# Moving the stacking of the rotary and content operand parts from direct SBUF copies to a route through internal DRAM buffers

A Trainium2 kernel in raw Bass, reviewed for correctness before it was run.

## The reference

~~~python
import numpy as np
import jax
import jax.numpy as jnp
def _softmax(x, axis=-1):
    return jax.nn.softmax(x, axis=axis)
def _gelu(x):
    return jax.nn.gelu(x, approximate=True)
def _silu(x):
    return jax.nn.silu(x)
def _sigmoid(x):
    return jax.nn.sigmoid(x)
def _layernorm(x, axis=-1, eps=1e-05):
    m = jnp.mean(x, axis=axis, keepdims=True)
    v = jnp.var(x, axis=axis, keepdims=True)
    return (x - m) / jnp.sqrt(v + eps)
def _scatter_add(tgt, idx, src, axis=0):
    return tgt.at[idx].add(src)
def _segment_sum(src, seg, n):
    return jax.ops.segment_sum(src, seg, n)
kernel_name = 'mk_hybrid_d1_jaxref_r4_7b079f'
def setup_inputs(seed: int=0):
    np.random.seed(seed)
    _w = jnp.asarray
    def _L0_attn_a_setup():
        import math
        import jax, jax.numpy as jnp
        import numpy as np
        N_HEAD = 16
        N_EMBD = 256
        HEAD_DIM = N_EMBD // N_HEAD
        SHARED = 16
        PRIV = HEAD_DIM - SHARED
        B, T = (4, 512)
        STD = 0.02
        key = jax.random.key(seed)
        ks = jax.random.split(key, 6)
        x = jax.random.normal(ks[0], (B, T, N_EMBD), dtype=jnp.float32)
        W_share = jax.random.normal(ks[1], (N_EMBD, SHARED), dtype=jnp.float32) * STD
        Wq = jax.random.normal(ks[2], (N_EMBD, N_HEAD * PRIV), dtype=jnp.float32) * STD
        Wk = jax.random.normal(ks[3], (N_EMBD, N_HEAD * PRIV), dtype=jnp.float32) * STD
        Wv = jax.random.normal(ks[4], (N_EMBD, N_EMBD), dtype=jnp.float32) * STD
        Wo = jax.random.normal(ks[5], (N_EMBD, N_EMBD), dtype=jnp.float32) * STD
        return {'hidden_states': x, 'W_share': W_share, 'b_share': jnp.zeros((SHARED,), jnp.float32), 'Wq': Wq, 'bq': jnp.zeros((N_HEAD * PRIV,), jnp.float32), 'Wk': Wk, 'bk': jnp.zeros((N_HEAD * PRIV,), jnp.float32), 'Wv': Wv, 'bv': jnp.zeros((N_EMBD,), jnp.float32), 'Wo': Wo, 'bo': jnp.zeros((N_EMBD,), jnp.float32)}
    _L0_attn_a_in = _L0_attn_a_setup()
    def _L0_attn_b_setup():
        import jax, jax.numpy as jnp
        import numpy as np
        N_EMBD = 256
        N_HEAD = 16
        HEAD_DIM = N_EMBD // N_HEAD
        KV_RANK = 64
        Q_RANK = 128
        ROPE_DIM = 32
        B, T = (2, 512)
        EPS = 1e-06
        def _rope_tables(T, dim):
            inv_freq = 1.0 / 10000.0 ** (np.arange(0, dim, 2, dtype=np.float32) / dim)
            t = np.arange(T, dtype=np.float32)
            freqs = np.outer(t, inv_freq)
            emb = np.concatenate([freqs, freqs], -1)
            return (jnp.asarray(np.cos(emb)), jnp.asarray(np.sin(emb)))
        def _apply_rope(x, cos, sin):
            d2 = x.shape[-1] // 2
            x1, x2 = (x[..., :d2], x[..., d2:])
            rot = jnp.concatenate([-x2, x1], axis=-1)
            return x * cos[None, None, :, :] + rot * sin[None, None, :, :]
        key = jax.random.key(seed)
        ks = jax.random.split(key, 10)
        def w(k, fan_in, fan_out):
            return jax.random.normal(k, (fan_in, fan_out), dtype=jnp.float32) * fan_in ** (-0.5)
        return {'x': jax.random.normal(ks[0], (B, T, N_EMBD), dtype=jnp.float32), 'W_kv': w(ks[1], N_EMBD, KV_RANK), 'g_kv': jnp.ones((KV_RANK,), dtype=jnp.float32), 'W_kdec': w(ks[2], KV_RANK, N_HEAD * HEAD_DIM), 'W_vdec': w(ks[3], KV_RANK, N_HEAD * HEAD_DIM), 'W_q': w(ks[4], N_EMBD, Q_RANK), 'W_qdec': w(ks[5], Q_RANK, N_HEAD * HEAD_DIM), 'W_krope': w(ks[6], N_EMBD, N_HEAD * ROPE_DIM), 'W_qrope': w(ks[7], Q_RANK, N_HEAD * ROPE_DIM), 'W_o': w(ks[8], N_HEAD * HEAD_DIM, N_EMBD)}
    _L0_attn_b_in = _L0_attn_b_setup()
    def _L0_ffn_setup():
        import jax, jax.numpy as jnp
        import numpy as np
        BLOCK = 16
        _GRID = jnp.array([0.0, 0.5, 1.0, 1.5, 2.0, 3.0, 4.0, 6.0], dtype=jnp.float32)
        _MID = jnp.array([0.25, 0.75, 1.25, 1.75, 2.5, 3.5, 5.0], dtype=jnp.float32)
        def fp4_quant_dequant(x):
            shape = x.shape
            xb = x.reshape(shape[:-1] + (shape[-1] // BLOCK, BLOCK))
            scale = jnp.max(jnp.abs(xb), axis=-1, keepdims=True) / 6.0
            scale = jnp.maximum(scale, jnp.float32(1e-12))
            xn = xb / scale
            idx = jnp.searchsorted(_MID, jnp.abs(xn))
            q = _GRID[idx] * jnp.sign(xn) * scale
            return q.reshape(shape)
        def fp4_linear(x, w):
            xq = fp4_quant_dequant(x)
            wq = fp4_quant_dequant(w)
            return jnp.einsum('bsk,nk->bsn', xq, wq)
        key = jax.random.key(seed)
        k1, k2, k3, k4 = jax.random.split(key, 4)
        H, I = (256, 704)
        x = jax.random.normal(k1, (4, 1024, H), dtype=jnp.float32)
        w_gate = jax.random.normal(k2, (I, H), dtype=jnp.float32) * 0.02
        w_up = jax.random.normal(k3, (I, H), dtype=jnp.float32) * 0.02
        w_down = jax.random.normal(k4, (H, I), dtype=jnp.float32) * 0.02
        return {'x': x, 'w_gate': w_gate, 'w_up': w_up, 'w_down': w_down}
    _L0_ffn_in = _L0_ffn_setup()
    _d = {'L0_attn_a_hidden_states': _L0_attn_a_in['hidden_states'], 'L0_attn_a_W_share': _L0_attn_a_in['W_share'], 'L0_attn_a_b_share': _L0_attn_a_in['b_share'], 'L0_attn_a_Wq': _L0_attn_a_in['Wq'], 'L0_attn_a_bq': _L0_attn_a_in['bq'], 'L0_attn_a_Wk': _L0_attn_a_in['Wk'], 'L0_attn_a_bk': _L0_attn_a_in['bk'], 'L0_attn_a_Wv': _L0_attn_a_in['Wv'], 'L0_attn_a_bv': _L0_attn_a_in['bv'], 'L0_attn_a_Wo': _L0_attn_a_in['Wo'], 'L0_attn_a_bo': _L0_attn_a_in['bo'], 'L0_attn_b_W_kv': _L0_attn_b_in['W_kv'], 'L0_attn_b_g_kv': _L0_attn_b_in['g_kv'], 'L0_attn_b_W_kdec': _L0_attn_b_in['W_kdec'], 'L0_attn_b_W_vdec': _L0_attn_b_in['W_vdec'], 'L0_attn_b_W_q': _L0_attn_b_in['W_q'], 'L0_attn_b_W_qdec': _L0_attn_b_in['W_qdec'], 'L0_attn_b_W_krope': _L0_attn_b_in['W_krope'], 'L0_attn_b_W_qrope': _L0_attn_b_in['W_qrope'], 'L0_attn_b_W_o': _L0_attn_b_in['W_o'], 'L0_ffn_w_gate': _L0_ffn_in['w_gate'], 'L0_ffn_w_up': _L0_ffn_in['w_up'], 'L0_ffn_w_down': _L0_ffn_in['w_down']}
    _x0 = _d['L0_attn_a_hidden_states']
    _d['L0_attn_a_hidden_states'] = jax.random.normal(jax.random.fold_in(jax.random.key(seed), 1), (8, 1024, 256), dtype=_x0.dtype)
    del _x0
    return _d
def reference(L0_attn_a_hidden_states, L0_attn_a_W_share, L0_attn_a_b_share, L0_attn_a_Wq, L0_attn_a_bq, L0_attn_a_Wk, L0_attn_a_bk, L0_attn_a_Wv, L0_attn_a_bv, L0_attn_a_Wo, L0_attn_a_bo, L0_attn_b_W_kv, L0_attn_b_g_kv, L0_attn_b_W_kdec, L0_attn_b_W_vdec, L0_attn_b_W_q, L0_attn_b_W_qdec, L0_attn_b_W_krope, L0_attn_b_W_qrope, L0_attn_b_W_o, L0_ffn_w_gate, L0_ffn_w_up, L0_ffn_w_down):
    def _L0_attn_a_ref(hidden_states, W_share, b_share, Wq, bq, Wk, bk, Wv, bv, Wo, bo):
        import math
        import jax, jax.numpy as jnp
        import numpy as np
        N_HEAD = 16
        N_EMBD = 256
        HEAD_DIM = N_EMBD // N_HEAD
        SHARED = 16
        PRIV = HEAD_DIM - SHARED
        B, T = (4, 512)
        STD = 0.02
        x = hidden_states
        Bt, Tt, C = x.shape
        share = x @ W_share + b_share
        share_h = jnp.broadcast_to(share[:, None, :, :], (Bt, N_HEAD, Tt, SHARED))
        q_priv = (x @ Wq + bq).reshape(Bt, Tt, N_HEAD, PRIV).transpose(0, 2, 1, 3)
        k_priv = (x @ Wk + bk).reshape(Bt, Tt, N_HEAD, PRIV).transpose(0, 2, 1, 3)
        q = jnp.concatenate([share_h, q_priv], axis=-1)
        k = jnp.concatenate([share_h, k_priv], axis=-1)
        v = (x @ Wv + bv).reshape(Bt, Tt, N_HEAD, HEAD_DIM).transpose(0, 2, 1, 3)
        scale = 1.0 / math.sqrt(HEAD_DIM)
        att = jnp.einsum('bhqd,bhkd->bhqk', q, k) * scale
        causal = jnp.tril(jnp.ones((Tt, Tt), dtype=bool))
        att = jnp.where(causal[None, None, :, :], att, -jnp.inf)
        att = jax.nn.softmax(att, axis=-1)
        y = jnp.einsum('bhqk,bhkd->bhqd', att, v)
        y = y.transpose(0, 2, 1, 3).reshape(Bt, Tt, C)
        y = y @ Wo + bo
        return y
    def _L0_attn_b_ref(x, W_kv, g_kv, W_kdec, W_vdec, W_q, W_qdec, W_krope, W_qrope, W_o):
        import jax, jax.numpy as jnp
        import numpy as np
        N_EMBD = 256
        N_HEAD = 16
        HEAD_DIM = N_EMBD // N_HEAD
        KV_RANK = 64
        Q_RANK = 128
        ROPE_DIM = 32
        B, T = (2, 512)
        EPS = 1e-06
        def _rope_tables(T, dim):
            inv_freq = 1.0 / 10000.0 ** (np.arange(0, dim, 2, dtype=np.float32) / dim)
            t = np.arange(T, dtype=np.float32)
            freqs = np.outer(t, inv_freq)
            emb = np.concatenate([freqs, freqs], -1)
            return (jnp.asarray(np.cos(emb)), jnp.asarray(np.sin(emb)))
        def _apply_rope(x, cos, sin):
            d2 = x.shape[-1] // 2
            x1, x2 = (x[..., :d2], x[..., d2:])
            rot = jnp.concatenate([-x2, x1], axis=-1)
            return x * cos[None, None, :, :] + rot * sin[None, None, :, :]
        Bx, Tx, C = x.shape
        kv_c = x @ W_kv
        kv_c = kv_c * jax.lax.rsqrt(jnp.mean(kv_c * kv_c, axis=-1, keepdims=True) + EPS) * g_kv
        q_c = x @ W_q
        def heads(y, d):
            return y.reshape(Bx, Tx, N_HEAD, d).transpose(0, 2, 1, 3)
        k_content = heads(kv_c @ W_kdec, HEAD_DIM)
        v = heads(kv_c @ W_vdec, HEAD_DIM)
        q_content = heads(q_c @ W_qdec, HEAD_DIM)
        k_rope = heads(x @ W_krope, ROPE_DIM)
        q_rope = heads(q_c @ W_qrope, ROPE_DIM)
        cos, sin = _rope_tables(Tx, ROPE_DIM)
        q_rope = _apply_rope(q_rope, cos, sin)
        k_rope = _apply_rope(k_rope, cos, sin)
        q = jnp.concatenate([q_content, q_rope], axis=-1)
        k = jnp.concatenate([k_content, k_rope], axis=-1)
        scale = 1.0 / jnp.sqrt(jnp.float32(q.shape[-1]))
        scores = jnp.einsum('bhqd,bhkd->bhqk', q, k) * scale
        causal = jnp.tril(jnp.ones((Tx, Tx), dtype=bool))
        scores = jnp.where(causal[None, None], scores, jnp.float32(-jnp.inf))
        attn = jax.nn.softmax(scores, axis=-1)
        out = jnp.einsum('bhqk,bhkd->bhqd', attn, v)
        out = out.transpose(0, 2, 1, 3).reshape(Bx, Tx, N_HEAD * HEAD_DIM)
        return out @ W_o
    def _L0_ffn_ref(x, w_gate, w_up, w_down):
        import jax, jax.numpy as jnp
        import numpy as np
        BLOCK = 16
        _GRID = jnp.array([0.0, 0.5, 1.0, 1.5, 2.0, 3.0, 4.0, 6.0], dtype=jnp.float32)
        _MID = jnp.array([0.25, 0.75, 1.25, 1.75, 2.5, 3.5, 5.0], dtype=jnp.float32)
        def fp4_quant_dequant(x):
            shape = x.shape
            xb = x.reshape(shape[:-1] + (shape[-1] // BLOCK, BLOCK))
            scale = jnp.max(jnp.abs(xb), axis=-1, keepdims=True) / 6.0
            scale = jnp.maximum(scale, jnp.float32(1e-12))
            xn = xb / scale
            idx = jnp.searchsorted(_MID, jnp.abs(xn))
            q = _GRID[idx] * jnp.sign(xn) * scale
            return q.reshape(shape)
        def fp4_linear(x, w):
            xq = fp4_quant_dequant(x)
            wq = fp4_quant_dequant(w)
            return jnp.einsum('bsk,nk->bsn', xq, wq)
        gate = fp4_linear(x, w_gate)
        y = fp4_linear(x, w_up)
        h = jax.nn.silu(gate) * y
        return fp4_linear(h, w_down)
    x = L0_attn_a_hidden_states
    x = x + _L0_attn_a_ref(_layernorm(x, axis=-1), L0_attn_a_W_share, L0_attn_a_b_share, L0_attn_a_Wq, L0_attn_a_bq, L0_attn_a_Wk, L0_attn_a_bk, L0_attn_a_Wv, L0_attn_a_bv, L0_attn_a_Wo, L0_attn_a_bo)
    x = x + _L0_ffn_ref(_layernorm(x, axis=-1), L0_ffn_w_gate, L0_ffn_w_up, L0_ffn_w_down)
    x = x + _L0_attn_b_ref(_layernorm(x, axis=-1), L0_attn_b_W_kv, L0_attn_b_g_kv, L0_attn_b_W_kdec, L0_attn_b_W_vdec, L0_attn_b_W_q, L0_attn_b_W_qdec, L0_attn_b_W_krope, L0_attn_b_W_qrope, L0_attn_b_W_o)
    x = x + _L0_ffn_ref(_layernorm(x, axis=-1), L0_ffn_w_gate, L0_ffn_w_up, L0_ffn_w_down)
    return x
_drawn_inputs = setup_inputs
def setup_inputs(seed=0):
    import zlib
    import numpy as np
    out = dict(_drawn_inputs(seed))
    spreads = {'L0_attn_a_b_share': (0.0, 0.8),
     'L0_attn_a_bv': (0.0, 0.1),
     'L0_attn_a_bo': (0.0, 0.1),
     'L0_attn_b_g_kv': (1.0, 0.2)}
    factors = {'L0_attn_a_W_share': 8.0, 'L0_attn_a_Wv': 3.889}
    for name, (base, spread) in spreads.items():
        noise = np.random.default_rng([zlib.crc32(name.encode()), seed]).standard_normal(out[name].shape)
        drawn = base * np.exp(spread * noise) if base else spread * noise
        out[name] = jnp.asarray(drawn.astype(out[name].dtype))
    for name, factor in factors.items():
        out[name] = (out[name] * factor).astype(out[name].dtype)
    return out
~~~

## The kernel before

This version passed the check below.

Parts that the change does not touch are left out, as marked.

~~~python
import numpy as np
from contextlib import ExitStack
import concourse.bass as bass
from concourse import mybir
from concourse.alu_op_type import AluOpType as ALU
F32 = mybir.dt.float32
F16 = mybir.dt.float16
BF16 = mybir.dt.bfloat16
I32 = mybir.dt.int32
ACT = mybir.ActivationFunctionType
AX = mybir.AxisListType
P = 128
NB, T, C = 8, 1024, 256
NT = T // P
KC = C // P
DS = 16
H, DH, DR = 16, 16, 32
G = 4
RKV, RQ = 64, 128
HID = 704
HH = HID // 2
BLK = 16
HCH = ((0, 128), (128, 128), (256, 96))
STACK_DMAS = 40
EPS_LN, EPS_RMS = 1e-5, 1e-6
SCALE_A = 1.0 / np.sqrt(DS)
SCALE_B = 1.0 / np.sqrt(DH + DR)
MASKED = -1e30
MAGIC = 1.5 * 2 ** 22
EXPONENT = 0x7F800000
TOP_BITS = -32768
RSQRT_SEED = float(0x5F3759DF)
X_UP, W_UP = 2.0 ** 6, 2.0 ** 8
DOWN = 1.0 / (X_UP * W_UP)
M_CHUNKS = [(qt, c) for qt in range(NT) for c in range(qt // 4 + 1)]
E_CHUNKS = [(kt, c) for kt in range(NT) for c in range(kt // 4, 2)]
NCH = len(E_CHUNKS)
def m_range(qt, c):
    return 512 * c, min(512 * (c + 1), P * (qt + 1)), c == qt // 4
def e_range(kt, c):
    return max(512 * c, P * kt), 512 * (c + 1), c == kt // 4
class Chain:
    def __init__(self, eng, sem):
        self.eng, self.sem, self.n = eng, sem, 0
    def go(self, ins):
        self.n += 1
        ins.then_inc(self.sem, 1)
    def wait(self):
        self.eng.wait_ge(self.sem, self.n)
    def step(self, ins):
        self.go(ins)
        self.wait()
def side_by_side(*programs):
    heads = [[next(p, None), p] for p in programs]
    while any(h[0] is not None for h in heads):
        first = min((h for h in heads if h[0] is not None), key=lambda h: h[0])
        yield first[0]
        first[0] = next(first[1], None)
def one_after_another(*programs):
    last = 0.0
    for p in programs:
        for t in p:
            assert t >= last - 1e-6, (p, t, last)
            last = t
            yield t
M_LAG, X_LAG, N_LAG, E_LAG, CAUSAL_LAG = 1.9, 1.0, 1.5, 0.6, 1.0
GU_AT, TANH_AT, HT_AT, HTC_AT, DOWN_AT, ADD_AT = -0.55, -0.3, 1.7, 1.8, 1.05, 1.5
WT_START, WT_STEP = 20.0, 1.3
GU_LENGTH, DOWN_LENGTH = 0.15, 0.2
XU_FIRST, XV_FIRST = 3, 8
MOST_STRETCH = 1.2
LAST_STRETCH = 0.8
T_LENGTH = {"M": 0.8, "N": 2.5, "E": 0.9, "X": 0.5, "O": 1.5}
STRETCH = {"out_b": 0.7, "project": 1.0, "ff": 4.0, "latents": 1.0, "att_a": 0.75}
E_ALONE, E_LAST = 32, 4
def group_steps(g):
    n_e = n_x = G * NCH
    steps = [("M", i) for i in range(n_x if g == 0 else 0)] + [("N", 0)]
    x = 0
    for i in range(n_e):
        steps.append(("E", i))
        while g < 3 and x < n_x and x * (n_e - E_ALONE - E_LAST) < n_x * (i + 1 - E_ALONE):
            steps.append(("X", x))
            x += 1
    steps += [("O", 0), ("O", 1)]
    times = [sum(T_LENGTH[kind] for kind, _ in steps[:u]) for u in range(len(steps) + 1)]
    return steps, times
T_STEPS, T_TIMES = zip(*(group_steps(g) for g in range(4)))
def ff_times(tiles, first):
    ev, n = [], 2 * len(tiles)
    at = {}
    if first:
        pair = [1.7, 2.7]
        k0 = 4.2
        ev += [(0.0, "moments", 0), (1.15, "norm", 0)]
    else:
        k0 = 0.8
    t = k0
# ... lines 99 to 114 left out
def build(nc, x, wsh, bsh, wv, bv, wo, bo, wkv, gkv, wkd, wvd, wq, wqd, wkr, wqr, wob, wg, wu, wd,
          cosT, sinT, delta8, sel4, y):
    ctx = ExitStack()
    with ctx:
        def sb(name, shape, dt=F32):
            return ctx.enter_context(nc.sbuf_tensor(name, shape, dt))
        def sem(name):
            return ctx.enter_context(nc.semaphore(name))
        WGU = [sb(n, [P, KC, 2 * HID], F16) for n in ("WGU_hi", "WGU_lo")]
        WD = [sb(n, [P, 6, C], F16) for n in ("WD_hi", "WD_lo")]
        WSH = sb("WSH", [P, KC, P])
        WV = sb("WV", [P, KC, C])
        WO = sb("WO", [P, KC, C])
        WKV = sb("WKV", [P, KC, RKV])
        WQ = sb("WQ", [P, KC, RQ])
        WKD = sb("WKD", [P, C])
        WVD = sb("WVD", [P, C])
        WQD = sb("WQD", [P, C])
        WKR = sb("WKR", [P, KC, 4, P])
        WKX = sb("WKX", [P, KC, 4, P])
        WQR = sb("WQR", [P, 4, P])
        WQX = sb("WQX", [P, 4, P])
        WOB = sb("WOB", [P, KC, C])
        COS = sb("COS", [P, T])
        SIN = sb("SIN", [P, T])
        BV = sb("BV", [P, C])
        BO = sb("BO", [P, C])
        BSH = sb("BSH", [P, 1])
        BSA = sb("BSA", [P, 1])
        GKV = sb("GKV", [P, 1])
        IDF = sb("IDF", [P, P])
        IDB = sb("IDB", [P, P], BF16)
        IDH = sb("IDH", [P, P], F16)
        TRI = sb("TRI", [P, P], BF16)
        DELTA = sb("DELTA", [32, 8])
        SEL = sb("SEL", [32, 4])
        XU = sb("XU", [P, NT, C])
        XV = sb("XV", [P, NT, C])
        XN = sb("XN", [P, NT, C])
        XT2 = sb("XT2", [P, 2, KC * 256])
        XTB = sb("XTB", [P, KC, T])
        QC = sb("QC", [P, T])
        KVT = sb("KVT", [P, T])
        AO = sb("AO", [P, NT, C])
        QX = sb("QX", [P, T], F16)
        KX = sb("KX", [P, G, T], F16)
        CLQ = sb("CLQ", [RKV, T], F16)
        CHK = sb("CHK", [RKV, T], F16)
        VB = sb("VB", [P, 2, NT, G, 32])
        HQ = sb("HQ", [P, 2, 2, 384], F16)
        ST6 = sb("ST6", [P, NT, 6])
        MV = sb("MV", [P, NT, 2])
        S8 = sb("S8", [P, 10, NT])
        NM = sb("NM", [P, G, NT])
        NM2 = sb("NM2", [P, G, 4])
        NMA = sb("NMA", [P, 2, NT])
        RD = sb("RD", [P, 2, 4, G])
        RDA = sb("RDA", [P, NT])
        BMX = sb("BMX", [P, 2, 5, 32])
        BMH = sb("BMH", [P, 2, 5, HH // BLK])
        YTS = XT2[:, 0, :].rearrange("p (b n) -> p b n", b=2)
        BIG = sb("BIG", [P, 12288])
        QS = [BIG[:, 4096 * i:4096 * i + 2048].bitcast(F16).rearrange("p (s t) -> p s t", s=G) for i in range(2)]
        KS = [BIG[:, 4096 * i + 2048:4096 * i + 4096].bitcast(F16).rearrange("p (s t) -> p s t", s=G)
              for i in range(2)]
        PT = BIG[:, 8192:12288].rearrange("p (b s t) -> p b s t", b=2, s=G)
        OTB = BIG[:, 8192:9216]
        RAWG, RAWD = BIG[:, 0:11 * C], BIG[:, 11 * C:11 * C + 2 * HID]
        SC = sb("SC", [P, 6920])
        SHA, SHB = SC[:, 0:512].bitcast(F16), SC[:, 512:1024].bitcast(F16)
        VA = SC[:, 1536:1536 + NT * 257].rearrange("p (t n) -> p t n", t=NT)
        YA = SC[:, 3592:3848]
        XNF = XN[:, :, :].rearrange("p t n -> p (t n)")
        PA_AT = []
        for kt, c in E_CHUNKS:
            q0, q1, _ = e_range(kt, c)
            PA_AT.append((q0, q1))
        PA1, PA2 = XNF, SC[:, 4224:4224 + 2688]
        def pa(n):
            kt = E_CHUNKS[n][0]
            at = sum(T - P * k for k in range(kt)) + PA_AT[n][0] - P * kt
            w = PA_AT[n][1] - PA_AT[n][0]
            return PA1[:, at:at + w] if kt < 2 else PA2[:, at - 1920:at - 1920 + w]
        Q1, Q2 = SC[:, 0:512], SC[:, 512:1024]
        XQ = SC[:, 1024:2048].bitcast(F16)
        XQP = SC[:, 2048:4096].bitcast(F16).rearrange("p (h n) -> p h n", h=2)
        TH = SC[:, 4096:4096 + HH]
        HA = SC[:, 4448:4448 + HH]
        HB = SC[:, 4800:4800 + HH]
        H1 = SC[:, 5152:5152 + HH]
        H2 = SC[:, 5504:5504 + HH]
        HV = SC[:, 5856:5856 + 176].bitcast(F16)
        HQT = SC[:, 6144:6912].bitcast(F16).rearrange("p (b n) -> p b n", b=2)
        SQ = SC[:, 0:512]
        KVN = SC[:, 512:1024].rearrange("p (t n) -> p t n", t=NT)
        RT = SC[:, 0:2048].rearrange("p (b n) -> p b n", b=4)
        RHI = [SC[:, 3848 + 1024 * i:4360 + 1024 * i].bitcast(F16) for i in range(2)]
        RLO = [SC[:, 4360 + 1024 * i:4872 + 1024 * i].bitcast(F16) for i in range(2)]
        CHI = [SC[:, 5896:6408].bitcast(F16), CHK[:, :]]
        CLO = [CLQ[:, :], SC[:, 6408:6920].bitcast(F16)]
        PS = ctx.enter_context(nc.psum_tensor("PS", [P, 8, 512], F32))
        B5, B6, B7 = PS[:, 5, :], PS[:, 6, :], PS[:, 7, :]
        B7H = B7.bitcast(F16)
        arrived = sem("arrived")
        released = [sem("released_0"), sem("released_1")]
        phase_sems = []
        def psem(name):
            phase_sems.append(sem(name))
            return phase_sems[-1]
        zeroed = psem("zeroed")
        consts = psem("consts")
        loaded = psem("loaded")
        stored = psem("stored")
        moved = psem("moved")
        vec_chain = psem("vec_chain")
        pool_chain = psem("pool_chain")
        w_quant = psem("w_quant")
        w_psum = psem("w_psum")
        w_high = psem("w_high")
        w_copied = psem("w_copied")
        moments_ready = psem("moments_ready")
        xn_ready = psem("xn_ready")
        xt_psum = psem("xt_psum")
        xt_ready = psem("xt_ready")
        sh_psum = psem("sh_psum")
        sh_ready = psem("sh_ready")
        shlo_ready = psem("shlo_ready")
        va_psum = psem("va_psum")
        va_ready = psem("va_ready")
        ones_ready = psem("ones_ready")
        bias_added = psem("bias_added")
        am_psum = psem("am_psum")
        am_done = psem("am_done")
        anm_ready = psem("anm_ready")
        anm_psum = psem("anm_psum")
        amrow_ready = psem("amrow_ready")
        ae_psum = psem("ae_psum")
        ae_done = psem("ae_done")
        acausal_done = psem("acausal_done")
        apv_psum = psem("apv_psum")
        ya_ready = psem("ya_ready")
        yt_psum = psem("yt_psum")
        yt_ready = psem("yt_ready")
        o_psum = psem("o_psum")
        o_added = psem("o_added")
        xq_ready = psem("xq_ready")
        x_rounded = psem("x_rounded")
        xq_parts = psem("xq_parts")
        gu_psum = psem("gu_psum")
        tanh_ready = psem("tanh_ready")
        h_ready = psem("h_ready")
        hq_ready = psem("hq_ready")
        h_rounded = psem("h_rounded")
        hq_parts = psem("hq_parts")
        ht_psum = psem("ht_psum")
        hqt_ready = psem("hqt_ready")
        d_psum = psem("d_psum")
        d_added = psem("d_added")
        kv_psum = psem("kv_psum")
        sq_ready = psem("sq_ready")
        kvn_ready = psem("kvn_ready")
        kvt_psum = psem("kvt_psum")
        kvt_ready = psem("kvt_ready")
        qc_psum = psem("qc_psum")
        qc_ready = psem("qc_ready")
        vb_psum = psem("vb_psum")
        vb_ready = psem("vb_ready")
        pj_psum = psem("pj_psum")
        rope_parts = psem("rope_parts")
        rope_ready = psem("rope_ready")
        hi_ready = psem("hi_ready")
        lo_ready = psem("lo_ready")
        rlo_ready = psem("rlo_ready")
        stacked = psem("stacked")
        extras_in = psem("extras_in")
        m_psum = psem("m_psum")
        m_done = psem("m_done")
        nm_ready = psem("nm_ready")
        nm_psum = psem("nm_psum")
        mrow_ready = psem("mrow_ready")
        e_psum = psem("e_psum")
        e_done = psem("e_done")
        causal_done = psem("causal_done")
        pv_done = psem("pv_done")
        ot_ready = psem("ot_ready")
        ot_psum = psem("ot_psum")
        ao_ready = psem("ao_ready")
        block = ctx.enter_context(nc.Block())
        FIRST_SEM, LAST_SEM = phase_sems[0].num, phase_sems[-1].num
        assert [s.num for s in phase_sems] == list(range(FIRST_SEM, LAST_SEM + 1))
        def phase_end(eng, p):
            eng.drain().then_inc(arrived, 1)
            eng.wait_ge(released[p % 2], 1)
            eng.drain()
        def weight_tiles(n):
            src = PS[:, n % 2, 0:C]
            if n < 11:
                cols = slice(n * P, (n + 1) * P)
                return WGU[0][:, :, cols], WGU[1][:, :, cols], src.rearrange("p (k n) -> p k n", k=KC)
            m = HCH[(n - 11) % 3][1]
            return WD[0][0:m, n - 11, :], WD[1][0:m, n - 11, :], src[0:m, :]
        def spread(ap, nb):
            return ap.unsqueeze(2).broadcast_to([P, nb, BLK])
        def blocks(ap):
            return ap.rearrange("p (b j) -> p b j", j=BLK)
        def ring(u, kind):
            return PS[:, u % (5 if kind == "M" else 3), :]
        def maxima_done(g, kind, i):
            return i + 1 + (G * NCH if kind == "X" and g == 0 else 0)
        OUT_B, LATENTS, ATT_A = ("out_b", (), 10.5), ("latents", (), 24.0), ("att_a", (), 62.0)
        XU_PARTS, XV_PARTS = [(tuple(range(n)), tuple(range(n, NT))) for n in (XU_FIRST, XV_FIRST)]
        def project_group(g, beside=True):
            return ("project", (g, beside), 14.5)
        def feed_forward(*args):
            return ("ff", args, ff_times(*args[1:])[1])
        def tasks(n, old, new):
            if n == 0:
                return ([OUT_B] if old else []) + [project_group(1)] + \
                    ([feed_forward(XV, XV_PARTS[0], True)] if old else [])
            if n == 1:
                return ([feed_forward(XV, XV_PARTS[1], False)] if old and XV_PARTS[1] else []) + [project_group(2)] + ([ATT_A] if new else [])
            if n == 2:
                return [project_group(3)] + ([feed_forward(XU, XU_PARTS[0], True)] if new else [])
            return [feed_forward(XU, XU_PARTS[1], False), LATENTS, project_group(0)] if new else []
        def run_phase(eng, p, group, todo, library):
            if "begin" in library:
                library["begin"]()
            stretch = 1.0
            if isinstance(group, int) and todo:
                stretch = T_TIMES[group][-1] / sum(STRETCH[task] * length for task, _, length in todo)
                stretch = min(stretch * (LAST_STRETCH if group == 3 else 1.0), MOST_STRETCH)
            side, t0, before = [], 0.0, None
            for name, args, length in todo:
                if name in library:
                    side.append(library[name](*args, t0, stretch * STRETCH[name], before))
                t0 += stretch * STRETCH[name] * length
                before = (name, args)
            main = []
            if isinstance(group, int) and "attend" in library:
                main = [library["attend"](group, any(n == "out_b" for n, *_ in todo))]
            elif group == "weights" and "weights" in library:
                main = [library["weights"]()]
            for _ in side_by_side(*main, one_after_another(*side)):
                pass
            phase_end(eng, p)
        def whole_program(eng, library, prologue):
            prologue()
            phase_end(eng, 0)
            run_phase(eng, 1, "weights", [ATT_A], library)
            run_phase(eng, 2, None, [feed_forward(XU, range(NT), True)], library)
            run_phase(eng, 3, None, [LATENTS, project_group(0, False)], library)
            for n in range(4):
                run_phase(eng, 4 + n, n, tasks(n, False, True), library)
            with eng.Fori(1, NB - 1):
                for n in range(4):
                    run_phase(eng, 8 + n, n, tasks(n, True, True), library)
            for n in range(4):
                run_phase(eng, 12 + n, n, tasks(n, True, False), library)
            run_phase(eng, 16, None, [OUT_B, feed_forward(XV, range(NT), True)], library)
        @block.sync
        def _(sp):
            def close(p):
                sp.wait_ge(arrived, 4)
                sp.sem_clear(range(FIRST_SEM, LAST_SEM + 1))
                sp.sem_clear(arrived)
                sp.sem_clear(released[(p + 1) % 2])
                sp.drain().then_inc(released[p % 2], 1)
            n_load = [0]
            def load(dst, src):
                n_load[0] += 1
                sp.dma_start(dst, src).then_inc(loaded, 16)
            def load_x(b):
                sp.dma_start(XU[:, :, :], x[bass.ds(b, 1), :, :].rearrange("a (t p) c -> p (a t) c", p=P))\
                  .then_inc(loaded, 16)
            def store_y(b):
                sp.dma_start(y[bass.ds(b, 1), :, :].rearrange("a (t p) c -> p (a t) c", p=P), XV[:, :, :])\
                  .then_inc(stored, 16)
                sp.wait_ge(stored, 16)
            def extras():
                sp.dma_start(QX[32:96, :], CLQ[:, :]).then_inc(extras_in, 16)
                for s in range(G):
                    sp.dma_start(KX[32 + 16 * s:48 + 16 * s, s, :],
                                 CHK[16 * s:16 * s + 16, :]).then_inc(extras_in, 16)
            def stack(g):
                n = 0
                for side, dst in ((0, QS[g % 2]), (1, KS[g % 2])):
                    sp.wait_ge(rlo_ready, 2 * (side + 1))
                    for j, part in enumerate((RHI, RHI, RLO) if side == 0 else (RHI, RLO, RHI)):
                        for s in range(G):
                            sp.dma_start(dst[32 * j:32 * j + 32, s, :],
                                         part[side][32 * s:32 * s + 32, :]).then_inc(stacked, 16)
                            n += 1
                    sp.wait_ge(lo_ready, 2 * (side + 1))
                    for s in range(G):
                        for j, part in enumerate((CHI, CHI) if side == 0 else (CHI, CLO)):
                            sp.dma_start(dst[96 + 16 * j:112 + 16 * j, s, :],
                                         part[side][16 * s:16 * s + 16, :]).then_inc(stacked, 16)
                            n += 1
                assert n == STACK_DMAS, n
                sp.wait_ge(stacked, 16 * STACK_DMAS)
            def group_phase(p, n, old, new, b):
                extras()
                if n == 1:
                    if old:
                        if XV_PARTS[1]:
                            sp.wait_ge(d_added, len(XV_PARTS[1]))
                        store_y(b - 1)
                    sp.dma_start(XV[:, :, :], XU[:, :, :]).then_inc(moved, 16)
                    sp.wait_ge(moved, 16)
                    if new:
                        load_x(b + 1)
                if n < 3 or new:
                    stack((n + 1) % 4)
                sp.wait_ge(extras_in, 16 * 5)
                close(p)
            sp.wait_ge(zeroed, 6)
            kpn = "(k p) n -> p k n"
            raw = RAWG.rearrange("p (c n) -> p c n", n=C)
            load(raw[:, 0:5, :], wg[0:640, :].rearrange("(c p) n -> p c n", p=P))
            load(raw[0:64, 5, :], wg[640:704, :])
            load(raw[64:128, 5, :], wu[0:64, :])
            load(raw[:, 6:11, :], wu[64:704, :].rearrange("(c p) n -> p c n", p=P))
            load(RAWD.rearrange("p (c n) -> p c n", n=HID), wd.rearrange("(c p) n -> p c n", p=P))
            for block in (1, 2, 3):
                load(WSH[:, :, 32 * block:32 * block + DS], wsh.rearrange(kpn, p=P))
                for dst in (BSH, BSA):
                    load(dst[32 * block:32 * block + DS, :], bsh.rearrange("(p a) -> p a", a=1))
            for dst, src in ((WV, wv), (WO, wo), (WKV, wkv), (WQ, wq), (WOB, wob)):
                load(dst[:, :, :], src.rearrange(kpn, p=P))
            load(WKD[0:RKV, :], wkd)
            load(WVD[0:RKV, :], wvd)
            load(WQD[:, :], wqd)
            load(WKR[:, :, :, :].rearrange("p k w n -> p k (w n)"), wkr.rearrange(kpn, p=P))
            load(WQR[:, :, :].rearrange("p w n -> p (w n)"), wqr)
            load(COS[:, :], cosT)
            load(SIN[:, :], sinT)
            load(BV[:, :], bv.rearrange("(a n) -> a n", a=1).broadcast_to([P, C]))
            load(BO[:, :], bo.rearrange("(a n) -> a n", a=1).broadcast_to([P, C]))
            load(GKV[0:RKV, :], gkv.rearrange("(p a) -> p a", a=1))
            load(DELTA[:, :], delta8)
            load(SEL[:, :], sel4)
            assert n_load[0] == LOADS - 1, n_load
            load_x(0)
            sp.wait_ge(loaded, 16 * LOADS)
            close(0)
            close(1)
            close(2)
            stack(0)
            close(3)
            for n in range(4):
                group_phase(4 + n, n, False, True, 0)
            with sp.Fori(1, NB - 1) as b:
                for n in range(4):
                    group_phase(8 + n, n, True, True, b)
            for n in range(4):
                group_phase(12 + n, n, True, False, NB - 1)
            close(16)
            store_y(NB - 1)
        @block.gpsimd
        def _(pool):
# ... lines 475 to 494 left out
            def attend(g, _):
                for u, (kind, i) in enumerate(T_STEPS[g]):
                    if kind == "E" and i % G == G - 1:
                        ch = i // G
# ... lines 499 to 505 left out
            def att_a(t0, k, before):
# ... lines 507 to 509 left out
                po.tensor_tensor(XU[:, :, :], XU[:, :, :], BO[:, :].unsqueeze(1).broadcast_to([P, NT, C]),
                                 ALU.add).then_inc(bias_added, 1)
                for n, (kt, c) in enumerate(E_CHUNKS):
                    if e_range(kt, c)[2]:
                        yield t0 + (30.4 + 0.9 * n) * k
# ... lines 515 to 518 left out
            def project(g, beside, t0, k, before):
                for n in range(4):
                    side, cols = n // 2, slice(512 * (n % 2), 512 * (n % 2) + 512)
                    yield t0 + (2.8 * n + 2.5) * k
                    pool.wait_ge(rope_parts, 2 * n + 2)
# ... lines 524 to 526 left out
                    pool.wait_ge(hi_ready, 2 * n + 1)
                    po.tensor_tensor(RLO[side][:, cols], RT[:, 2 * (n % 2), :], RHI[side][:, cols],
                                     ALU.subtract).then_inc(rlo_ready, 1)
            def ff(xb, tiles, first, t0, k, before):
# ... lines 531 to 555 left out
        def _(pe):
# ... lines 557 to 579 left out
            def attend(g, _):
                def free(u):
                    back = 5 if T_STEPS[g][u][0] == "M" else 3
                    if u < back:
                        return
# ... lines 585 to 591 left out
                def values(n):
                    kt, c = E_CHUNKS[n]
                    q0, q1, diagonal = e_range(kt, c)
                    if diagonal:
                        pe.wait_ge(causal_done, kt + 1)
                    else:
                        pe.wait_ge(e_done, G * (n + 1))
                    for s in range(G):
# ... lines 600 to 602 left out
                    last.then_inc(pv_done, 1)
                for u, (t, (kind, i)) in enumerate(zip(T_TIMES[g], T_STEPS[g])):
                    yield t
                    if kind == "O" and i == 0:
# ... lines 607 to 609 left out
                    if kind in ("M", "X"):
                        if kind == "X" and i == 0:
                            pe.wait_ge(stacked, 16 * STACK_DMAS)
                        q, kk = (QS[(g + (kind == "X")) % 2], KS[(g + (kind == "X")) % 2])
                        s, (qt, c) = i // NCH, M_CHUNKS[i % NCH]
# ... lines 615 to 625 left out
                    elif kind == "E":
# ... lines 627 to 636 left out
                        if s == G - 1 and n >= 1:
                            values(n - 1)
                    else:
                        pe.wait_ge(ot_ready, i + 1)
                        for j in range(4):
# ... lines 642 to 663 left out
            def att_a(t0, kf, before):
# ... lines 665 to 711 left out
                yield from side_by_side(transposes(), products())
                for i, (qt, c) in enumerate(M_CHUNKS):
                    yield t0 + (15.6 + 0.9 * i) * kf
                    o = PS[:, 5 + i % 2, :]
# ... lines 716 to 728 left out
                tr(B7[0:8, 0:P], NMA[:, 0, :], IDF[:, :]).then_inc(anm_psum, 1)
                for n, (kt, c) in enumerate(E_CHUNKS):
                    yield t0 + (29.5 + 0.9 * n) * kf
                    o = PS[:, 5 + n % 2, :]
# ... lines 733 to 773 left out
            def ff_rest(xb, tiles, first, t0, kf, before):
# ... lines 775 to 778 left out
                for t, kind, i in ff_times(tiles, first)[0]:
# ... lines 780 to 793 left out
                    elif kind == "ht":
# ... lines 795 to 801 left out
                        used7.append((hqt_ready, i + 1))
                    else:
                        take7()
                        n_mm = 0
# ... lines 806 to 845 left out
            def project(g, beside, t0, kf, before):
# ... lines 847 to 851 left out
                for u in range(8):
                    yield t0 + (1 + 1.4 * u) * kf
                    side, c, rope = u // 4, (u % 4) // 2, u % 2 == 0
                    cols = slice(512 * c, 512 * c + 512)
                    if u == 0:
                        pe.wait_ge(vb_ready, 1)
                    if rope:
                        if u >= 2:
                            pe.wait_ge(rope_parts, u)
                        if side == 0:
                            mm(B5, WQR[:, g, :], QC[:, cols], start=True, stop=True)
                            yield t0 + (1.3 + 1.4 * u) * kf
                            last = mm(B6, WQX[:, g, :], QC[:, cols], start=True, stop=True)
                        else:
                            for w, o in ((WKR, B5), (WKX, B6)):
                                if o is B6:
                                    yield t0 + (1.4 + 1.4 * u) * kf
                                for k in range(KC):
                                    last = mm(o, w[:, k, g, :], XTB[:, k, cols], start=(k == 0), stop=(k == KC - 1))
                    else:
                        if u >= 3:
                            pe.wait_ge(lo_ready, u // 2)
                        w, latent = (WQD, QC) if side == 0 else (WKD, KVT)
                        last = mm(B7[0:64, :], w[:, 64 * g:64 * g + 64], latent[:, cols], start=True, stop=True)
                    last.then_inc(pj_psum, 1)
# ... lines 877 to 899 left out
        def _(act):
# ... lines 901 to 907 left out
            def attend(g, _):
                for u, (t, (kind, i)) in enumerate(zip(T_TIMES[g], T_STEPS[g])):
                    if kind == "E":
                        yield t + E_LAG
# ... lines 912 to 934 left out
            def att_a(t0, k, before):
# ... lines 936 to 946 left out
                def shared():
                    for p in range(4):
                        yield t0 + (8.2 + 2 * p) * k
                        act.wait_ge(sh_psum, p + 1)
                        for dst, bias in ((SHA, BSA), (SHB, BSH)):
                            ac.activation(dst[:, 256 * p:256 * p + 256], B5[:, 0:256], ACT.Identity,
                                          bias=bias[:, 0:1]).then_inc(sh_ready, 1)
                yield from side_by_side(transposed(), shared())
                for n, (kt, c) in enumerate(E_CHUNKS):
                    yield t0 + (29.9 + 0.9 * n) * k
                    q0, q1, _ = e_range(kt, c)
                    act.wait_ge(ae_psum, n + 1)
                    if n == 0 and before:
                        act.wait_ge(stacked, 16 * STACK_DMAS)
                    ac.activation(pa(n), PS[:, 5 + n % 2, 0:q1 - q0], ACT.Exp, scale=SCALE_A).then_inc(ae_done, 1)
                for qt in range(NT):
# ... lines 963 to 968 left out
            def ff(xb, tiles, first, t0, k, before):
                for t, kind, i in ff_times(tiles, first)[0]:
# ... lines 971 to 980 left out
                    elif kind == "tanh":
                        yield t0 + k * t
                        act.wait_ge(gu_psum, i + 1)
                        if i == 0 and before and before[0] == "project":
                            act.wait_ge(stacked, 16 * STACK_DMAS)
                        ac.activation(TH, B5[:, 0:HH], ACT.Tanh, scale=0.5 * DOWN).then_inc(tanh_ready, 1)
                    elif kind == "htcopy":
# ... lines 988 to 1012 left out
            def project(g, beside, t0, k, before):
# ... lines 1014 to 1017 left out
                for u in range(8):
                    side, c, rope = u // 4, (u % 4) // 2, u % 2 == 0
                    cols = slice(512 * c, 512 * c + 512)
                    yield t0 + (1 + 1.4 * u + (2.2 if rope else 1.2)) * k
                    if rope:
                        act.wait_ge(rope_ready, u // 2 + 1)
                        ac.activation(RHI[side][:, cols], RT[:, 2 * (u // 2 % 2), :], ACT.Copy).then_inc(hi_ready, 1)
                    else:
                        act.wait_ge(pj_psum, u + 1)
                        if beside:
                            act.wait_ge(extras_in, 16 * 5)
                        ac.activation(CHI[side][0:64, cols], B7[0:64, :], ACT.Copy).then_inc(hi_ready, 1)
            whole_program(act, {"attend": attend, "att_a": att_a, "out_b": out_b, "ff": ff, "latents": latents,
                                "project": project, "weights": weights}, lambda: None)
        @block.vector
        def _(dve):
# ... lines 1034 to 1100 left out
            def weights():
                for src, nb, t0 in ((RAWG, 11 * C // BLK, 0.0), (RAWD, 2 * HID // BLK, 0.6 * WT_START)):
# ... lines 1103 to 1109 left out
                    ve.tensor_tensor(blocks(src), blocks(t2), spread(bm[:, 1, :], nb), ALU.mult).then_inc(w_quant, 1)
                    dve.wait_ge(w_quant, 1 if nb == 11 * C // BLK else 2)
                for n in range(17):
                    yield WT_START + (n + 1.0) * WT_STEP
# ... lines 1114 to 1116 left out
            def attend(g, after_out):
                for u, (t, (kind, i)) in enumerate(zip(T_TIMES[g], T_STEPS[g])):
                    o = ring(u, kind)
                    if kind == "E":
                        continue
                    yield t + {"M": M_LAG, "N": N_LAG - 0.2, "X": X_LAG, "O": 0.5}[kind]
                    if kind in ("M", "X"):
                        s, (qt, c) = i // NCH, M_CHUNKS[i % NCH]
                        k0, k1, _ = m_range(qt, c)
                        dve.wait_ge(m_psum, maxima_done(g, kind, i))
                        out = NM[:, s, qt:qt + 1] if c == 0 else NM2[:, s, qt - 4:qt - 3]
                        ve.tensor_reduce(out, o[:, 0:k1 - k0], AX.X, ALU.max, negate=True).then_inc(m_done, 1)
                    elif kind == "N":
# ... lines 1130 to 1148 left out
            def att_a(t0, k, before):
# ... lines 1150 to 1153 left out
                for p in range(4):
                    yield t0 + (8.4 + 2 * p) * k
                    cols = slice(256 * p, 256 * p + 256)
                    for n, (dst, hi, block) in enumerate(((SHA, SHB, 1), (SHB, SHB, 2))):
                        rows = slice(32 * block, 32 * block + 32)
                        dve.wait_ge(sh_ready, 2 * p + 2)
                        ve.scalar_tensor_tensor(dst[rows, cols], B5[rows, 0:256], BSH[rows, 0:1], hi[rows, cols],
                                                ALU.add, ALU.subtract).then_inc(shlo_ready, 1)
                    dve.wait_ge(va_psum, p + 1)
                    ve.tensor_tensor(VA[:, 2 * p:2 * p + 2, 0:C], B6.rearrange("p (t n) -> p t n", t=2),
                                     BV[:, :].unsqueeze(1).broadcast_to([P, 2, C]), ALU.add).then_inc(va_ready, 1)
                for i, (qt, c) in enumerate(M_CHUNKS):
                    yield t0 + (16.0 + 0.9 * i) * k
                    dve.wait_ge(am_psum, i + 1)
# ... lines 1168 to 1258 left out
            def project(g, beside, t0, k, before):
# ... lines 1260 to 1271 left out
                def content_low():
                    for n in range(4):
                        side, cols = n // 2, slice(512 * (n % 2), 512 * (n % 2) + 512)
                        yield t0 + (2.8 * n + 4.3) * k
                        dve.wait_ge(hi_ready, 2 * n + 2)
                        ve.tensor_tensor(CLO[side][0:64, cols], B7[0:64, :], CHI[side][0:64, cols],
                                         ALU.subtract).then_inc(lo_ready, 1)
                yield from side_by_side(ropes(), content_low())
# ... lines 1280 to 1283 left out
LOADS = 32
A_, B_, F_ = "L0_attn_a_", "L0_attn_b_", "L0_ffn_"
ORDER = [A_ + "hidden_states", A_ + "W_share", A_ + "b_share", A_ + "Wv", A_ + "bv", A_ + "Wo", A_ + "bo",
         B_ + "W_kv", B_ + "g_kv", B_ + "W_kdec", B_ + "W_vdec", B_ + "W_q", B_ + "W_qdec",
         B_ + "W_krope", B_ + "W_qrope", B_ + "W_o", F_ + "w_gate", F_ + "w_up", F_ + "w_down"]
def tables():
# ... lines 1290 to 1293 left out
    return {"cosT": np.ascontiguousarray(np.tile(np.cos(ang).T, (4, 1)), np.float32),
            "sinT": np.ascontiguousarray(np.tile(np.sin(ang).T, (4, 1)), np.float32),
            "delta8": (rows[:, None] % 8 == np.arange(8)[None, :]).astype(np.float32),
            "sel4": (rows[:, None] // 8 == np.arange(4)[None, :]).astype(np.float32)}
def kernel(**inputs):
# ... lines 1299 to 1303 left out
    args = [nc.dram_tensor("in_" + n, a.shape, mybir.dt.from_np(a.dtype), kind="ExternalInput").ap()
            for n, a in arrays.items()]
    out = nc.dram_tensor("out_y", (NB, T, C), F32, kind="ExternalOutput").ap()
# ... lines 1307 to 1310 left out
~~~

## The change

Each head group's scores need the fp16 high and low parts of the rotary and content projections regrouped from 32-row and 16-row head strips into the stacked operands `QS` and `KS`. Forty small SBUF-to-SBUF copies did this before. The new version writes each part once to an internal DRAM buffer, waits for those writes, and reads it back through a rearranged pattern that places all four heads at once. Eight stores and ten wide loads replace the forty copies, and `STACK_DMAS` becomes 10 so that every consumer waits for the new total.

~~~diff
--- before.py
+++ after.py
@@ -20,9 +20,9 @@
 HID = 704
 HH = HID // 2
 BLK = 16
 HCH = ((0, 128), (128, 128), (256, 96))
-STACK_DMAS = 40
+STACK_DMAS = 10
 EPS_LN, EPS_RMS = 1e-5, 1e-6
 SCALE_A = 1.0 / np.sqrt(DS)
 SCALE_B = 1.0 / np.sqrt(DH + DR)
 MASKED = -1e30
@@ -211,8 +211,10 @@
         RHI = [SC[:, 3848 + 1024 * i:4360 + 1024 * i].bitcast(F16) for i in range(2)]
         RLO = [SC[:, 4360 + 1024 * i:4872 + 1024 * i].bitcast(F16) for i in range(2)]
         CHI = [SC[:, 5896:6408].bitcast(F16), CHK[:, :]]
         CLO = [CLQ[:, :], SC[:, 6408:6920].bitcast(F16)]
+        rope_parts_d = nc.dram_tensor("rope_parts_d", (2, 2, P, T), F16, kind="Internal").ap()
+        content_parts_d = nc.dram_tensor("content_parts_d", (2, 2, 64, T), F16, kind="Internal").ap()
         PS = ctx.enter_context(nc.psum_tensor("PS", [P, 8, 512], F32))
         B5, B6, B7 = PS[:, 5, :], PS[:, 6, :], PS[:, 7, :]
         B7H = B7.bitcast(F16)
         arrived = sem("arrived")
@@ -284,8 +286,9 @@
         rope_ready = psem("rope_ready")
         hi_ready = psem("hi_ready")
         lo_ready = psem("lo_ready")
         rlo_ready = psem("rlo_ready")
+        spilled = psem("spilled")
         stacked = psem("stacked")
         extras_in = psem("extras_in")
         m_psum = psem("m_psum")
         m_done = psem("m_done")
@@ -395,23 +398,22 @@
                 for s in range(G):
                     sp.dma_start(KX[32 + 16 * s:48 + 16 * s, s, :],
                                  CHK[16 * s:16 * s + 16, :]).then_inc(extras_in, 16)
             def stack(g):
-                n = 0
                 for side, dst in ((0, QS[g % 2]), (1, KS[g % 2])):
                     sp.wait_ge(rlo_ready, 2 * (side + 1))
-                    for j, part in enumerate((RHI, RHI, RLO) if side == 0 else (RHI, RLO, RHI)):
-                        for s in range(G):
-                            sp.dma_start(dst[32 * j:32 * j + 32, s, :],
-                                         part[side][32 * s:32 * s + 32, :]).then_inc(stacked, 16)
-                            n += 1
+                    for j, part in enumerate((RHI, RLO)):
+                        sp.dma_start(rope_parts_d[side, j, :, :], part[side]).then_inc(spilled, 16)
                     sp.wait_ge(lo_ready, 2 * (side + 1))
-                    for s in range(G):
-                        for j, part in enumerate((CHI, CHI) if side == 0 else (CHI, CLO)):
-                            sp.dma_start(dst[96 + 16 * j:112 + 16 * j, s, :],
-                                         part[side][16 * s:16 * s + 16, :]).then_inc(stacked, 16)
-                            n += 1
-                assert n == STACK_DMAS, n
+                    for j, part in enumerate((CHI, CLO)):
+                        sp.dma_start(content_parts_d[side, j, :, :], part[side][0:64, :]).then_inc(spilled, 16)
+                    sp.wait_ge(spilled, 16 * 4 * (side + 1))
+                    for j, part in enumerate((0, 0, 1) if side == 0 else (0, 1, 0)):
+                        sp.dma_start(dst[32 * j:32 * j + 32, :, :], rope_parts_d[side, part, :, :]
+                                     .rearrange("(s p) t -> p s t", p=32)).then_inc(stacked, 16)
+                    for j, part in enumerate((0, 0) if side == 0 else (0, 1)):
+                        sp.dma_start(dst[96 + 16 * j:112 + 16 * j, :, :], content_parts_d[side, part, :, :]
+                                     .rearrange("(s p) t -> p s t", p=16)).then_inc(stacked, 16)
                 sp.wait_ge(stacked, 16 * STACK_DMAS)
             def group_phase(p, n, old, new, b):
                 extras()
                 if n == 1:
~~~

## The check

The check is the build for the chip, then a run in the instruction-level simulator with its race detector on. The run must end, and the outputs must be finite and agree with the reference within bounds. The ways it can end:

A. it passes
B. a data race: two accesses to the same memory (SBUF, PSUM or DRAM) that nothing orders, a PSUM bank conflict among them
C. a semaphore race: a wait that different increments can meet, or an increment or clear that is not ordered with a wait and can change what the wait sees
D. deadlock or hang: instructions wait on each other for ever, whether the build finds the cycle, the simulator stops, or the run times out
E. NaN or inf turns up in an output or on the way
F. wrong values: finite, but they differ from the reference by more than the check allows
G. a read of memory that was never written or still holds another tile's data, or an access out of bounds
H. the build refuses the kernel: no space, an operand or instruction that the hardware rules do not allow, or a check of the builder such as low-precision accumulation
I. the chip stops the program with an error

## The review, before the run

**DRAM write to read.** This is the riskiest step, because the skill page "DMA: Bandwidth & Descriptors" says two DMAs on one queue are not ordered and that only the full semaphore count shows the data has landed. Each side issues two rope and two content stores, all on `spilled`. `sp.wait_ge(spilled, 16 * 4 * (side + 1))` asks for 64 and then 128. At side 0 only four stores have been issued, so 64 needs all four. At side 1 all eight are needed. No partial count can satisfy either wait.

**DRAM read to next write.** `stack` ends with `sp.wait_ge(stacked, 16 * STACK_DMAS)`. The next `stack` is issued by the same engine in a later phase. Within one call, side 1 stores go to index 1 while side 0 loads read index 0, so they are disjoint.

**Counts.** Loads are 3 + 2 per side over two sides, which is 10, so `stacked` ends at 160. The waiters shown (PE before the first X step, ACT before the first `pa(n)`, ACT before the first `TH`) all use `16 * STACK_DMAS`. None of the lines shown keeps 640. `spilled` is made by `psem`, so it lies inside `FIRST_SEM..LAST_SEM`. It is cleared in every `close`, and in each phase that calls `stack` only after sp has seen 128. Those are phase 3, the first batch, each of the six loop trips and the first three phases of the tail.

**Sources ready.**
- RHI: ACT's `hi_ready`, then Pool's `pool.wait_ge(hi_ready, 2 * n + 1)`, then `rlo_ready`. The wait for 2 or 4 covers both column halves of RHI and RLO.
- CHI: `dve.wait_ge(hi_ready, 2 * n + 2)`, then `lo_ready`. The wait covers CHI and CLO.
- The stores of CLQ (`CLO[0]`) are a new read. It comes after `lo_ready` reaches 2, when both halves are written.

**Sources reused.** TH, PA2 and the h buffers overlap RHI, RLO, CHI and CLO in `SC`. XQP also reaches 4096, past RHI[0]'s start at 3848. Every store finishes before sp passes the `spilled` wait. sp only then issues the loads that raise `stacked`. A consumer that sees 160 is therefore ordered after the store reads, and any chain that protected the old copies protects the new ones. CHK and CLQ are rewritten only by the next phase's `project`, behind the barrier and `extras_in`.

**Destinations.** Phase n writes buffer `(n + 1) % 2`. The current group uses `n % 2`. PT and OTB start at 8192, and `QS`/`KS` end there. RAWG and RAWD are finished in phase 1, two phases before `stack(0)`.

**Layout.** `"(s p) t -> p s t", p=32` gives [32, 4, 1024], where element (p, s, t) is row 32s + p. The old copies put the same row at `dst[32*j + p, s, t]`. With p=16 the content rows match in the same way. The part orders (0,0,1), (0,1,0), (0,0) and (0,1) reproduce RHI/RHI/RLO, RHI/RLO/RHI, CHI/CHI and CHI/CLO. The skill page "SBUF — State Buffer" takes partitions from dim 0 alone. Here the head regrouping is on the DRAM side, and the SBUF destination steps partitions only in dim 0.

**Uninitialised reads.** Each used `[128, 1024]` and `[64, 1024]` slab is stored whole before it is loaded. The stored low content of side 0 is never loaded, which is harmless. All transfers are F16 to F16, so no cast arises on the sync queue and the numbers are unchanged.

**Deadlock.** sp waits on rlo 2, lo 2, rlo 4 and lo 4 in the same order as before. The only addition is a wait on its own issued DMAs. Completion of `stacked` still depends on the same project work, so PE's X wait gains no new cycle.

**Build.** The new semaphore brings the phase set to 79, within the 256 on the core, of which some are reserved. The internal tensors take 1.5 MiB of DRAM and no SBUF. The rearranged load has the same form as the weight loads with `kpn`.

**Least trusted place.** The overlap of `SC` between the stored parts and the feed-forward scratch deserves the least trust, since parts of that code are not shown. The argument above makes the new reads finish no later than `stacked`, as the old ones did.

Chances: A 93%, B 2%, C 1%, D 1%, E 0.5%, F 0.5%, G 0.5%, H 1%, I 0.5%.

Forecast: A.

## The result

The version passed the check.

## Which parts matter

Each of these was run through the same check:

- the change without its part at lines 24 to 24 (from `STACK_DMAS = 40`) of the kernel before: deadlocked ("DeadlockException: Deadlock detected! / simulate(): machine quiescent with 5 timeline(s) still parked — deadlock: /   core 0 I-11016: parked on SemWait { wait: SyncWait { sync_type: semaphore, id: 102, ant_name: Some("released_1"), wait_mode: sem_ge_imm, wait_value: Some(1), wait_reg: None }, receive_overhead_ns: 4 }")
- the change without its part at lines 399 to 413 (from `n = 0`) of the kernel before: was refused by the build ("AssertionError: 40 /   line 1310, in kernel: build(nc, *args, out) /   line 377, in build: @block.sync")

## Why

**DRAM write, then read.** `stack` now stores a part to `rope_parts_d` or `content_parts_d` and reads it back on the same sync queue. What orders the two is `sp.wait_ge(spilled, 16 * 4 * (side + 1))`. Side 0 issues two rope and two content stores at 16 each, so 64 is reached only when all four have landed. Side 1 adds four, and 128 needs all eight. No wait can be met by part of the stores it covers. A wait for 16 or 32 could have passed with a slab not yet landed (not run).

**DRAM reuse.** Each side indexes its own slabs. The next call of `stack` comes in a later phase, after sp has passed `sp.wait_ge(stacked, 16 * STACK_DMAS)`. No store can then overwrite a slab still being read.

**The count of loads.** Three rope and two content loads per side give 10, so `stacked` ends at 160. All the printed waits scale with `STACK_DMAS`.

The run with 40 left in place shows the coupling. In code order, sp reaches `stack(0)` before `close(3)` and there waits for 640, while its loads can raise only 160. The other four engines stand at the end of phase 3 in `eng.wait_ge(released[p % 2], 1)`, which for p = 3 is `released_1`. Only sp's `close` raises it. They wait for sp, and sp waits for increments that no instruction will make. The tool message names a wait on `released_1` for 1 and counts five parked timelines, which agrees. It prints only that one wait, so the places of sp and of the other engines come from the code.

The run with the old copies and `STACK_DMAS` at 10 was refused with `AssertionError: 40`, from `assert n == STACK_DMAS, n`. That assertion is gone in the new version. A constant above the number of loads now appears as a deadlock rather than as a build error. One below it would let the waiters pass before every load has landed (not run).

**Sources.** `rlo_ready` at 2 or 4 follows both column halves of RHI and RLO on that side, since Pool waits on `hi_ready` before each subtraction. `lo_ready` does the same for CHI and CLO. The store of `CLO[0]`, which is CLQ, is a new read and comes after `lo_ready` reaches 2. CLQ is next written by a later phase's `project`, beyond the barrier.

**Scratch reuse.** sp issues a side's loads only after that side's stores are complete, so `stacked` at 160 implies that every store has finished reading SC. ACT's wait before TH and before `pa(n)` therefore still covers the sources. The guards of other scratch such as XQP lie in omitted lines. The clean race detector supports them.

**Layout.** `"(s p) t -> p s t"` with p = 32 puts DRAM row 32s + p at partition 32j + p, head s, as the old rope copies did. With p = 16 the content rows match too. Writing `(p s)` would have taken row 4p + s and mixed heads (not run). The SBUF destination steps partitions only in dim 0. The part orders repeat the old ones.

**Not settled.** No run removed the `spilled` wait, so its need rests on the code and the DMA ordering rule. No timing is shown, so it is open whether the DRAM route is faster.

## On a chip

No chip run is shown. By the skill page "DMA: Bandwidth & Descriptors" a full semaphore count means that the data has landed, and the code waits for full totals of all stores and loads, so the ordering should carry over. That page also gives each DMA a fixed cost of about 2 µs, so the store-then-load round trip may lengthen the path to `stacked`, which nothing shown measures.

## The review in hindsight

The forecast was right. Two steps decided it. One was showing that "No partial count can satisfy either wait" on `spilled`. The other was recounting the loads as 10 and checking that every printed waiter uses `16 * STACK_DMAS`. The run that kept 40 and deadlocked confirms that this count carries weight.

One small thing was missed. The review counted by hand but did not say that the change removed `assert n == STACK_DMAS, n`, the build check that used to guard that number. The run with the old copies and the new constant was stopped by exactly that assertion.

"any chain that protected the old copies protects the new ones" is sound for consumers gated by `stacked`, because loads follow stores. For scratch whose guards are omitted it remains an inference, and the review said as much.

## What to carry to other kernels

When copies are merged or split, recount the increments and compare them with every wait on that semaphore, including the issuing engine's own. Here the old constant with the new copies parked all five timelines. If an assertion that tied the count to the code is removed, a mismatch may get past the build: a wait above the total then deadlocks, and a wait below it can pass before all the data has landed. When a copy is rerouted through DRAM, look for a wait on the full total of the stores before the first read back, because sharing a DMA queue does not order them.
